# A change to a kernel

A Trainium2 kernel in raw Bass. Each change is traced through the code before it is run; then its result is given, and at the end why.

## The inputs

From the reference program:

~~~python
kernel_name = 'mk_adaln_d1_jaxref_r4_3edea1'
~~~

The reference program's inputs, by name, type and shape:

~~~text
L0_attn_x: float32 [8, 1024, 256]
L0_attn_Wq: float32 [256, 256]
L0_attn_bq: float32 [256]
L0_attn_Wk: float32 [256, 256]
L0_attn_bk: float32 [256]
L0_attn_Wv: float32 [256, 256]
L0_attn_bv: float32 [256]
L0_attn_Wp: float32 [256, 256]
L0_attn_bp: float32 [256]
L0_ffn_wqkv: float32 [2, 256, 1536]
L0_ffn_q_scale: float32 [2, 64]
L0_ffn_k_scale: float32 [2, 64]
L0_ffn_wo: float32 [2, 512, 256]
L0_ffn_ln_g: float32 [2, 256]
L0_ffn_ln_b: float32 [2, 256]
L0_ffn_w1: float32 [2, 256, 1364]
L0_ffn_b1: float32 [2, 1364]
L0_ffn_w2: float32 [2, 682, 256]
L0_ffn_b2: float32 [2, 256]
L0_c: float32 [8, 256]
L0_wmod: float32 [256, 1536]
~~~

## The kernel

This version passes the check below. Parts that the changes do not touch are left out, as marked.

~~~python
from contextlib import ExitStack
import numpy as np
import concourse.bass as bass
from concourse import mybir
F32 = mybir.dt.float32
F32R = mybir.dt.float32r
BF16 = mybir.dt.bfloat16
I32 = mybir.dt.int32
ALU = mybir.AluOpType
ACT = mybir.ActivationFunctionType
AX = mybir.AxisListType
P = 128
B, T, C = 8, 1024, 256
TB = T // P
CK = C // P
# ... lines 16 to 19 left out
G1 = H1 // 4
# ... lines 21 to 77 left out
class Signal:
    def __init__(self, sems, nc, name, per, by=1):
        self.sem, self.per, self.by, self.seen = sems.enter_context(nc.semaphore(name)), per, by, 0
        sems.signals.append(self)
    def at(self, i, n):
        return i * (self.per * self.by) + ((self.per + n) * self.by + 1)
    def before(self, i, n):
        return self.at(i, n - self.per)
class Chain(Signal):
    def start(self, eng, i):
        self.eng, self.i, self.seen = eng, i, 0
    def step(self, ins):
# ... lines 90 to 94 left out
def seed_rsqrt(eng, chain, y, v):
    bits_y, bits_v = y.bitcast(I32), v.bitcast(I32)
    chain.step(eng.tensor_scalar(bits_y, bits_v, 1, None, ALU.logical_shift_right))
    chain.step(eng.tensor_scalar(bits_y, bits_y, -1, 0x5f3759df, ALU.mult, ALU.add))
def newton_rsqrt(eng, chain, y, v, tmp):
    chain.step(eng.tensor_tensor(tmp, y, y, ALU.mult))
    chain.step(eng.scalar_tensor_tensor(out=tmp, in0=tmp, scalar=-0.5, in1=v, op0=ALU.mult, op1=ALU.mult))
    return eng.scalar_tensor_tensor(out=y, in0=tmp, scalar=1.5, in1=y, op0=ALU.add, op1=ALU.mult)
def modulation_stage(nc, sems, c_in, wmod, mod_dram):
    with ExitStack() as ctx:
        sb = lambda name, shape, dt=F32: ctx.enter_context(nc.sbuf_tensor(name, shape, dt))
# ... lines 106 to 126 left out
        stored = sems.enter_context(nc.semaphore("m_stored"))
        steps = Chain(sems, nc, "m_steps", 9)
        prime(nc, sems.signals)
        block = ctx.enter_context(nc.Block())
        @block.sync
        def _(sp):
# ... lines 133 to 135 left out
            sp.dma_start(mod_dram, mod[:, :, :]).then_inc(stored, 16)
            sp.wait_ge(stored, 16)
        @block.gpsimd
# ... lines 139 to 143 left out
        @block.scalar
# ... lines 145 to 147 left out
        @block.tensor
# ... lines 149 to 161 left out
        @block.vector
        def _(dve):
            steps.start(dve, 0)
            dve.wait_ge(exp_done, 1)
            steps.step(dve.tensor_scalar(grown[:, :], grown[:, :], 1.0, None, ALU.add))
            steps.step(dve.reciprocal(grown[:, :], grown[:, :]))
# ... lines 168 to 172 left out
            steps.step(dve.tensor_copy(mod[:, :, :], raw))
            scales, gates = mod[:, 1:5:3, :], mod[:, 2:6:3, :]
            steps.step(dve.tensor_scalar(scales, scales, 1.0, None, ALU.add))
            steps.step(dve.scalar_tensor_tensor(out=size[:, :, :], in0=gates, scalar=-1.0, in1=gates,
                                                op0=ALU.mult, op1=ALU.max))
            steps.step(dve.tensor_scalar(size[:, :, :], size[:, :, :], 0.25, None, ALU.max))
            steps.step(dve.tensor_scalar(sign[:, :, :], gates, 0.0, 2.0, ALU.is_ge, ALU.mult))
            steps.step(dve.tensor_scalar(sign[:, :, :], sign[:, :, :], 1.0, None, ALU.subtract))
            steps.step(dve.tensor_tensor(gates, size[:, :, :], sign[:, :, :], ALU.mult))
# ... lines 182 to 186 left out
NSTEP = len(STEPS1)
LAST = G1 - 1
DIAGONALS = [n for n, (half, s) in enumerate(STEPS1) if s >= 4 * half]
NDIAGONAL = len(DIAGONALS)
SCALE_PIECES = 16
SCALED = 12
# ... lines 193 to 199 stand in the diff
    before = sum(k for other, k in plan.items() if place(other) < place(at))
    return range(before, before + plan.get(at, 0))
UNIT_AT = ((5, 1), (3, 0), (2, 0), (0, 0), (5, 0), (4, 0), (1, 0), (4, 1), (7, 1), (7, 0), (6, 1), (6, 0))
UNITS = [(t, piece, pair) for t, piece in UNIT_AT for pair in range(2)]
assert sorted(UNIT_AT) == [(t, piece) for t in range(TB) for piece in range(t // 4 + 1)]
NUNIT = len(UNITS)
PER_STEP = NUNIT // NSTEP
UNIT_LEAD = 4
def units_at(g, n):
    k = PER_STEP * (n + UNIT_LEAD)
    group, k = (g + 1, k) if k < NUNIT else (g + 2, k - NUNIT)
    return [(group % G1, k + j, group // G1) for j in range(PER_STEP)]
# ... lines 212 to 223 stand in the diff
    units = [(("u", group, k), ahead + later) for group, k, later in units_at(g, n) if mode != "closing" or later == 0]
    fills = [(("s", g, n, 0), ahead)] + units[:1] + [(("s", g, n, 1), ahead)] + units[1:]
    if mode == "body":
        fills += [(what, ahead if g == 0 else 1) for what in PREP_AT.get((g, n), [])]
        fills += [(what, 0) for what in AFTER_AT.get((g, n), [])]
    return fills
def fill_orders():
    in_order = lambda table: [what for at in sorted(table, key=lambda at: ((at[0] - 1) % G1, at[1])) for what in table[at]]
    later_groups = [(g, n) for g in range(1, G1) for n in range(NSTEP)]
    body = [x for g, n in later_groups for x in step_fills(g, n, 0, "body")]
    body += [x for n in range(NSTEP) for x in step_fills(0, n, 1, "body")]
    lead = [(what, 0) for what in in_order(PREP_AT)] + [(("u", 0, k), 0) for k in range(NUNIT)]
    lead += [(("u", 1, k), 0) for k in range(PER_STEP * UNIT_LEAD)]
    lead += [x for n in range(NSTEP) for x in step_fills(0, n, 0, "lead")]
    closing = [x for g, n in later_groups for x in step_fills(g, n, 0, "closing")]
# ... lines 239 to 244 stand in the diff
    groups_first = lambda what: (what[1], what[2:]) if what[0] in "su" else (0, ())
    seen, counts = {}, {}
# ... lines 247 to 252 left out
def fills_before():
    before = {}
    for mode, order in ORDERS.items():
        last = {} if mode == "lead" else {SLOT_OF[what]: (what, at - 1) for what, at in ORDERS["body"]}
        for what, at in order:
            before[mode, what] = last.get(SLOT_OF[what])
            last[SLOT_OF[what]] = (what, at)
    return before
FILL_BEFORE = fills_before()
def attention_stage(nc, sems, x_in, w_in, b_in, mod_dram, x1_dram, f_dram, parts_unused, max_unused, turns):
    with ExitStack() as ctx:
        sb = lambda name, shape, dt=F32: ctx.enter_context(nc.sbuf_tensor(name, shape, dt))
        ps = lambda name, shape, dt=F32: ctx.enter_context(nc.psum_tensor(name, shape, dt))
        sig = lambda name, per, by=1: Signal(sems, nc, name, per, by)
        plain = lambda name: sems.enter_context(nc.semaphore(name))
        NW = 4
        NT = len(TERMS_Q)
        parts_dram = [nc.dram_tensor(f"a_parts_{n}", (2, C, T), F32, kind="Internal").ap() for n in "qk"]
# ... lines 271 to 287 left out
        for name in ("x", "f"):
            norms[name] = dict(stats=sb(f"a_{name}_stats", [P, TB, 6]), aggr=sb(f"a_{name}_aggr", [P, TB, 2]),
                               rstd=sb(f"a_{name}_rstd", [P, TB]), var=sb(f"a_{name}_var", [P, TB]),
# ... lines 291 to 301 stand in the diff
        nm = sb("a_nm", [P, 2, 2, TB])
        m_part = sb("a_m_part", [4 * TB, 2, P], F32R)
# ... lines 304 to 315 left out
        x_loaded = sig("a_x_loaded", 1, 16)
        mod_in_loaded = sig("a_mod_in_loaded", 1, 16)
        x_var = sig("a_x_var", 1)
        x_seeded = sig("a_x_seeded", 1)
        x_rstd = sig("a_x_rstd", 1)
        x_scaled = sig("a_x_scaled", SCALED)
        h_ready = sig("a_h_ready", 1)
        full = {key: sig(f"a_{key[0]}_full{key[1]}", n) for key, n in FILLS_OF.items()}
        read = {key: sig(f"a_{key[0]}_read{key[1]}", n) for key, n in FILLS_OF.items()}
# ... lines 325 to 331 stand in the diff
        max_turned = sig("a_max_turned", G1)
        max_hi = sig("a_max_hi", G1)
        max_taken = sig("a_max_taken", G1)
        NMAX = 4
        max_loaded = [sig(f"a_max_loaded{g}", NMAX, 16) for g in range(G1)]
        mod_loaded = sig("a_mod_loaded", 1, 16)
        xr_loaded = sig("a_xr_loaded", 1, 16)
        cleared = sig("a_cleared", 2 * G1 * NDIAGONAL)
        values_met = sig("a_values_met", G1 * NSTEP)
        out_read = sig("a_out_read", 2 * G1)
        out_turned = sig("a_out_turned", 2 * G1)
        out_taken = sig("a_out_taken", 2 * G1)
        yT_hi = sig("a_yT_hi", CK)
        gated = sig("a_gated", 4)
        biased = sig("a_biased", 1)
        x1_done = sig("a_x1_done", 2)
        f_var = sig("a_f_var", 1)
        f_seeded = sig("a_f_seeded", 1)
        f_rstd = sig("a_f_rstd", 1)
        f_scaled = sig("a_f_scaled", SCALED)
        f_done = sig("a_f_done", 1)
        x1_stored = sig("a_x1_stored", 1, 16)
        f_stored = sig("a_f_stored", 1, 16)
# ... lines 355 to 358 left out
        dve_steps = Chain(sems, nc, "a_dve_steps", 2 * NORM_STEPS + 2 * G1)
# ... lines 360 to 363 left out
        block = ctx.enter_context(nc.Block())
# ... lines 365 to 367 left out
        def run(eng, program):
            program("lead", 0)
# ... lines 370 to 372 left out
        def groups(mode, i):
            if mode == "lead":
                return [(0, 0)]
            later_groups = [(g, i) for g in range(1, G1)]
# ... lines 377 to 382 stand in the diff
        def _(sp):
            sp.dma_start(xl[:, :, :], rows_of(x_in, 0)).then_inc(x_loaded.sem, 16)
# ... lines 385 to 392 left out
            def load_x(a, at):
                _, turned, _, k = slot_of(("xT", CK - 1))
                sp.wait_ge(turned.sem, turned.at(a - 1, k + 1))
                sp.dma_start(xl[:, :, :], rows_of(x_in, at)).then_inc(x_loaded.sem, 16)
# ... lines 397 to 409 stand in the diff
                            .rearrange("(p r d) t -> r d p t", r=2, d=D1)
                        for r in range(2):
                            to = st[64 * r + j * D1:64 * r + (j + 1) * D1, 2 * g:2 * g + 2, :]
                            sp.dma_start(to.bitcast(F32), rows[r]).then_inc(stacks_loaded[g].sem, 16)
            def scores_are_met(g, i):
                sp.wait_ge(values_met.sem, values_met.at(i, g * NSTEP))
# ... lines 416 to 433 left out
            def begin_next(a):
                load_x(a + 2, (a + 2) % turns)
# ... lines 436 to 446 stand in the diff
                pass_maxima(0, a + 1)
                scores_are_met(4, a)
# ... lines 449 to 457 left out
            store_parts(0, 0)
            store_parts(1, 0)
# ... lines 460 to 462 left out
            store_parts(2, 0)
            store_parts(3, 0)
            for g in range(1, G1):
# ... lines 466 to 482 left out
        @block.gpsimd
        def _(pool):
# ... lines 485 to 497 left out
            for r in range(2):
                rows = slice(64 * r, 64 * r + 64)
# ... lines 500 to 508 left out
            def modulate(dst, src, name, shift, scale, scaled, done, k, a):
                aggr, rstd = norms[name]["aggr"], norms[name]["rstd"]
                ts = slice(2 * (k % 4), 2 * (k % 4) + 2)
# ... lines 512 to 515 left out
                elif k < SCALED:
# ... lines 517 to 519 left out
                else:
                    pool.wait_ge(scaled.sem, scaled.at(a, SCALED))
                    ins = pool.tensor_tensor(dst[:, ts, :], dst[:, ts, :], shift.broadcast_to([P, 2, C]), ALU.add)
# ... lines 523 to 528 left out
            def modulate_f(k, a):
                modulate(f_t, x1, "f", modb[:, 1:2, :], modb[:, 2:3, :], f_scaled, f_done, k, a)
            def clear_future(g, n, a):
# ... lines 532 to 538 stand in the diff
                if q == 0:
                    pool_steps.start(pool, i)
                    pool.wait_ge(mod_loaded.sem, mod_loaded.at(i, 1))
                    pool.wait_ge(xr_loaded.sem, xr_loaded.at(i, 1))
                    pool_steps.step(pool.tensor_tensor(gate_bp[:, 0, :], modb[:, 0, :], b_p[:, :], ALU.mult))
                    pool_steps.end()
                ts = slice(2 * q, 2 * q + 2)
                ins = pool.tensor_tensor(x1[:, ts, :], x1[:, ts, :], gate_bp[:, :, :].broadcast_to([P, 2, C]), ALU.add)
                if q == 3:
                    ins.then_inc(biased.sem, 1)
            def add_rows(q, i):
                pool.wait_ge(biased.sem, biased.at(i, 1))
                pool.wait_ge(gated.sem, gated.at(i, 2 * (q // 2) + 2))
                ts = slice(2 * q, 2 * q + 2)
                ins = pool.tensor_tensor(x1[:, ts, :], x1[:, ts, :], f_t[:, ts, :], ALU.add)
                if q % 2:
                    ins.then_inc(x1_done.sem, 1)
            def program(mode, i):
                if mode == "lead":
                    for k in range(SCALE_PIECES):
                        modulate_x(k, 1)
                for g, a in groups(mode, i):
                    for n in range(NSTEP):
# ... lines 562 to 566 left out
                        if mode != "lead":
                            for q in BIAS_AT.get((g, n), ()):
                                add_bias(q, i)
                        if mode == "body":
                            for k in pieces_at(X_AT, (g, n)):
                                modulate_x(k, i + 2)
                            for q in ROWS_AT.get((g, n), ()):
                                add_rows(q, i)
                if mode == "closing":
# ... lines 576 to 582 left out
                    pool.tensor_tensor(rows, rows, modb[:, 1:2, :].broadcast_to(shape), ALU.add).then_inc(end_done, 1)
            pool.sem_inc(x_scaled.sem, SCALED)
            run(pool, program)
        def inverse_root(act, chain, name, a):
            n = norms[name]
            act.wait_ge(var_of[name].sem, var_of[name].at(a, 1))
            chain.step(act.activation(n["log"][:, :], n["var"][:, :], ACT.Ln))
            act.activation(n["rstd"][:, :], n["log"][:, :], ACT.Exp, scale=-0.5).then_inc(seeded_of[name].sem, 1)
        @block.scalar
        def _(act):
# ... lines 593 to 598 left out
            def program(mode, i):
                chain = act_lead_steps if mode == "lead" else act_steps
                chain.start(act, 0 if mode == "lead" else i)
# ... lines 602 to 604 left out
                    act.activation(h_hi[:, what[1], :], slot[:, :], ACT.Copy).then_inc(done.sem, 1)
                def qk_high(what, a):
                    _, m, half = what
# ... lines 608 to 619 stand in the diff
                    step = g * NSTEP + n
# ... lines 621 to 629 stand in the diff
                    act.wait_ge(values_met.sem, values_met.at(a, g * NSTEP + (NSTEP if half else 4)))
                    act.wait_ge(out_turned.sem, out_turned.at(a, 2 * g + half))
                    act.activation(o_un[:, :], outp[:, :], ACT.Copy).then_inc(out_read.sem, 1)
                def maxima_high(g, a):
                    act.wait_ge(max_turned.sem, max_turned.at(a, g + 1))
                    for other in range(G1):
# ... lines 636 to 638 left out
                if mode == "lead":
# ... lines 640 to 642 left out
                    for m in MATRICES:
                        for half in range(2):
                            qk_high(("qk", m, half), 0)
# ... lines 646 to 660 stand in the diff
                                    high(what, xT_hi, i + 1)
                                elif what[0] == "qk":
                                    qk_high(what, i + 1)
                            for what in AFTER_AT.get((g, n), []):
                                if what[0] == "yT":
# ... lines 666 to 672 left out
                if mode == "closing":
                    copy_output(LAST, 1, i)
                    for c in range(CK):
                        high(("yT", c), yT_hi, i)
                    inverse_root(act, chain, "f", i)
            run(act, program)
        @block.tensor
        def _(pe):
            pe.wait_ge(const_made, 13)
            pe.wait_ge(lo_split, 1)
            def program(mode, i):
                def fill(what, a):
                    slot, filled, _, _ = slot_of(what)
                    before = FILL_BEFORE[mode, what]
                    if before is not None:
                        other, at = before
# ... lines 689 to 699 left out
                def three(out, lhs, rhs, first, last):
                    for j, (a, b) in enumerate(((0, 0), (0, 1), (1, 0))):
                        mm = pe.matmul(out, lhs[a], rhs[b], start=(first and j == 0), stop=(last and j == 2))
                    return mm
                def project_tokens(what, w, a):
                    slot, filled = fill(what, a)
                    for t in range(2):
                        tok = slice((2 * what[1] + t) * P, (2 * what[1] + t + 1) * P)
# ... lines 708 to 711 left out
                def project_qk(what, a):
# ... lines 713 to 717 left out
                    w, col = m // CK, slice((m % CK) * P, (m % CK + 1) * P)
                    tok = slice(512 * half, 512 * half + 512)
# ... lines 720 to 723 left out
                def prepare(what, a):
# ... lines 725 to 728 left out
                    elif what[0] == "qk":
# ... lines 730 to 732 left out
                def finish(what, a):
                    if what[0] == "yT":
                        if what[1] == 0:
                            pe.wait_ge(out_taken.sem, out_taken.at(a, 2 * G1))
                        turn_chunk(what, y, a)
                    else:
                        if what[1] == 0:
                            for c in range(CK):
                                read_of(("yT", c), a)
                        project_tokens(what, 3, a)
                def add_mask(slot, at, mask, spans):
                    for part, (lo, hi) in enumerate(spans):
                        for r in range(2):
                            rows = slice(64 * r, 64 * r + 64)
                            mm = pe.matmul(slot[:, 512 * r + at + lo:512 * r + at + hi], ident_h[rows, part, :],
                                           mask[rows, part, lo:hi], start=False, stop=(part == 1))
                    return mm
                def first_pass(g, k, a):
                    t, piece, pair = UNITS[k]
                    if k == 0:
                        pe.wait_ge(stacks_loaded[g].sem, stacks_loaded[g].at(a, 4 * NT))
                    slot, filled = fill(("u", g, k), a)
                    cols = min(512, (t + 1) * P - 512 * piece)
                    diagonal = piece == t // 4
                    for r in range(2):
                        rows = slice(64 * r, 64 * r + UROWS)
                        mm = pe.matmul(slot[:, 512 * r:512 * r + cols], q_st[rows, 2 * g + pair, t * P:(t + 1) * P],
                                       k_st[rows, 2 * g + pair, 512 * piece:512 * piece + cols],
                                       start=True, stop=not diagonal)
                    if diagonal:
                        mm = add_mask(slot, cols - P, mask_ts, ((0, P), (64, P)))
                    mm.then_inc(filled.sem, 1)
                def turn_maxima(g, a):
                    pe.wait_ge(nm_done.sem, nm_done.at(a, g + 1))
                    if mode != "lead" or g:
                        taken_g, taken_a = ((g - 1) % G1, a - (g == 0))
# ... lines 769 to 771 left out
                def scores(g, n, pair, a):
                    half, s = STEPS1[n]
                    lo = max(512 * half, P * s)
                    cols = 512 * (half + 1) - lo
                    slot, filled = fill(("s", g, n, pair), a)
                    for r in range(2):
                        rows = slice(64 * r, 64 * r + MROWS)
                        mm = pe.matmul(slot[:, 512 * r:512 * r + cols], k_st[rows, 2 * g + pair, s * P:(s + 1) * P],
                                       q_st[rows, 2 * g + pair, lo:lo + cols], start=True, stop=True)
                    mm.then_inc(filled.sem, 1)
                def meet_values(g, n, a):
                    half, s = STEPS1[n]
                    lo = max(512 * half, P * s) - 512 * half
                    for pair in range(2):
                        read_of(("s", g, n, pair), a)
                    if n in DIAGONALS:
                        pe.wait_ge(cleared.sem, cleared.at(a, 2 * (g * NDIAGONAL + DIAGONALS.index(n)) + 2))
                    if g == 0 and s % 2 == 0 and s >= 4 * half:
                        read_of(("v", s // 2), a)
                    if s == 0:
# ... lines 792 to 798 stand in the diff
                    pe.wait_ge(out_read.sem, out_read.at(a, 2 * g + half + 1))
                    pe.wait_ge(out_taken.sem, out_taken.at(a, 2 * g + half))
                    pe.wait_ge(max_taken.sem, max_taken.at(taken_a, taken_g + 1))
                    for t in range(4):
                        mm = pe.transpose(misc[:, t * P:(t + 1) * P], o_un[:, t * P:(t + 1) * P], ident[:, :])
                    mm.then_inc(out_turned.sem, 1)
                if mode == "lead":
                    for at in sorted(PREP_AT, key=lambda at: ((at[0] - 1) % G1, at[1])):
# ... lines 807 to 813 left out
                for g, a in groups(mode, i):
                    nxt, nxt_a = (g + 1) % G1, a + (g + 1) // G1
                    pe.wait_ge(max_loaded[g].sem, max_loaded[g].at(a, NMAX))
                    for n in range(NSTEP):
# ... lines 818 to 833 stand in the diff
                        if mode == "body":
                            for what in PREP_AT.get((g, n), []):
                                prepare(what, i + 1)
                            for what in AFTER_AT.get((g, n), []):
                                finish(what, i)
# ... lines 839 to 845 stand in the diff
                            finish(what, i)
            run(pe, program)
        @block.vector
        def _(dve):
            def program(mode, i):
                chain = lead_steps if mode == "lead" else dve_steps
                chain.start(dve, 0 if mode == "lead" else i)
                step = chain.step
# ... lines 854 to 857 left out
                def variances(name):
# ... lines 859 to 862 left out
                    step(ins)
                    dve.tensor_scalar(n["var"][:, :], n["aggr"][:, :, 1], LN_EPS, None, ALU.add)\
# ... lines 865 to 881 left out
                       .then_inc(back.sem, 1)
                def qk_low(what, a):
# ... lines 884 to 894 stand in the diff
                    dve.sem_inc(qk_split.sem, 1)
                def take_values(what, a):
                    slot, filled, back, k = slot_of(what)
                    dve.wait_ge(filled.sem, filled.at(a, k + 1))
                    dve.tensor_tensor(v_t[:, 2 * what[1]:2 * what[1] + 2, :, 0:D1],
                                      slot[:, 0:2 * C].rearrange("p (t h d) -> p t h d", t=2, d=D1),
                                      b_v[:, :, :].rearrange("p o (h d) -> p o h d", d=D1)
                                      .broadcast_to([P, 2, H1, D1]), ALU.add).then_inc(back.sem, 1)
                def reduce_unit(g, k, a):
                    t, piece, pair = UNITS[k]
                    slot, filled, back, n = slot_of(("u", g, k))
                    cols = min(512, (t + 1) * P - 512 * piece)
                    dve.wait_ge(filled.sem, filled.at(a, n + 1))
                    dve.reduce_max(mx[:, g % 2, :, pair, piece, t:t + 1],
                                   slot[:, :].rearrange("p (r c) -> p r c", r=2)[:, :, 0:cols], AX.X)\
# ... lines 910 to 921 left out
                def divide_output(g, half, a):
                    dve.wait_ge(out_turned.sem, out_turned.at(a, 2 * g + half + 1))
                    o = misc[:, :].rearrange("p (t h d) -> p t h d", t=4, h=4)
                    step(dve.reciprocal(o_rec[:, :, :], o[:, :, :, D1]))
# ... lines 926 to 929 left out
                def gate(what, a):
                    slot, filled, back, k = slot_of(what)
                    ts = slice(2 * what[1], 2 * what[1] + 2)
# ... lines 933 to 944 left out
                def finish(what, a):
                    if what[0] == "yT":
# ... lines 947 to 949 left out
                def x_statistics(a):
                    dve.wait_ge(x_loaded.sem, x_loaded.at(a, 1))
                    step(statistics("x", xl, range(TB)))
                    variances("x")
                if mode == "lead":
# ... lines 955 to 960 left out
                    step(normalise(xl, xl, "x", range(TB)))
                    dve.wait_ge(mod_in_loaded.sem, mod_in_loaded.at(0, 1))
                    step(dve.tensor_tensor(xl[:, :, :], xl[:, :, :], mod_in[:, 1:2, :].broadcast_to([P, TB, C]),
                                           ALU.mult))
                    dve.tensor_tensor(xl[:, :, :], xl[:, :, :], mod_in[:, 0:1, :].broadcast_to([P, TB, C]),
                                      ALU.add).then_inc(h_ready.sem, 1)
                    for c in range(CK):
                        low(("xT", c), xT_hi, 0)
                    for m in MATRICES:
# ... lines 970 to 984 left out
                for g, a in groups(mode, i):
                    nxt, nxt_a = (g + 1) % G1, a + (g + 1) // G1
                    for n in range(NSTEP):
                        units = [(group, k, a + later) for group, k, later in units_at(g, n)
# ... lines 989 to 997 stand in the diff
                        for group, k, at in units[1:]:
                            reduce_unit(group, k, at)
                        if n == NSTEP - 1 - UNIT_LEAD and has_maxima(mode, g):
                            maxima(nxt, nxt_a)
                        if mode == "body":
                            for what in PREP_AT.get((g, n), []):
                                if what[0] == "xT":
                                    low(what, xT_hi, i + 1)
                                elif what[0] == "qk":
# ... lines 1007 to 1009 left out
                            for what in AFTER_AT.get((g, n), []):
                                finish(what, i)
                            if g == 2 and n < TB:
# ... lines 1013 to 1015 left out
                                if n == TB - 1:
                                    step(ins)
# ... lines 1018 to 1023 left out
                            if (g, n) == (0, 10):
                                step(x1_statistics(1, i))
# ... lines 1026 to 1028 left out
                if mode == "closing":
                    divide_output(LAST, 1, i)
                    for at in sorted(AFTER_AT):
                        for what in AFTER_AT[at]:
# ... lines 1033 to 1035 left out
                    dve.tensor_tensor(x1[:, 4:TB, :], x1[:, 4:TB, :], f_t[:, 4:TB, :], ALU.add)\
                        .then_inc(x1_done.sem, 1)
                    dve.wait_ge(x1_done.sem, x1_done.at(i, 2))
                    step(statistics("f", x1, range(TB)))
# ... lines 1040 to 1043 left out
                    step(normalise(f_t, x1, "f", range(END)))
                    step(dve.tensor_tensor(f_t[:, 0:END, :], f_t[:, 0:END, :],
                                           modb[:, 2:3, :].broadcast_to([P, END, C]), ALU.mult))
                    dve.tensor_tensor(f_t[:, 0:END, :], f_t[:, 0:END, :], modb[:, 1:2, :].broadcast_to([P, END, C]),
                                      ALU.add).then_inc(end_done, 1)
# ... lines 1049 to 1052 left out
NWIN = T // WIN
# ... lines 1054 to 1065 left out
K_RING = 3
HALVES = 2
SPW = 2
SPS = SPW * NWIN
PPS = 2
FIRST = -4
TURN_AT, MEET_AT, OUT_AT = 1, 2, 3
# ... lines 1073 to 1079 left out
def key_slots(w):
    slots = [u % K_RING for _, u in key_blocks(w)]
    return slice(slots[0], slots[-1] + 1, max(slots[-1] - slots[0], 1))
def rotary_tables():
    f = np.float32
    half = np.arange(0, D2, 2, dtype=f)
    freqs = np.arange(T, dtype=f)[:, None] * (f(1.0) / f(10000.0) ** (half / f(D2)))[None, :]
    base = (half + f(0.4 * D2)) / f(1.4 * D2)
    scale = base[None, :] ** ((np.arange(T, dtype=f) - f(T // 2)) / f(WIN // 2))[:, None]
# ... lines 1089 to 1108 left out
        half = {0: 0, 8: 1}.get(s)
# ... lines 1110 to 1149 left out
def reached(eng, sem, n, by=1):
    if n > 0:
        eng.wait_ge(sem, n * by)
class Steps:
    def __init__(self, eng, sem):
        self.eng, self.sem, self.n = eng, sem, 0
    def step(self, ins):
# ... lines 1157 to 1159 left out
def layers_stage(nc, sems, pre, f_in, f_out, tables, weights, mod_dram, x1_dram, turns):
    with ExitStack() as ctx:
        sb = lambda name, shape, dt=F32: ctx.enter_context(nc.sbuf_tensor(f"{pre}_{name}", shape, dt))
        ps = lambda name, shape, dt=F32: ctx.enter_context(nc.psum_tensor(f"{pre}_{name}", shape, dt))
        plain = lambda name: sems.enter_context(nc.semaphore(f"{pre}_{name}"))
# ... lines 1165 to 1203 left out
        e_t = sb("e_t", [P, PPS, 4, WIN])
# ... lines 1205 to 1221 left out
        values_met = plain("values_met")
# ... lines 1223 to 1266 left out
        block = ctx.enter_context(nc.Block())
# ... lines 1268 to 1294 left out
        for n, at in ((0, 4), (1, 6)):
# ... lines 1296 to 1411 left out
        def _(pool):
# ... lines 1413 to 1450 left out
            def share_out(h, j):
                lo = WIN if h // SPW % NWIN == 0 else 0
                pool.wait_ge(share_done, PPS * h + j + 1)
                weights = e[:, h % 2, j, :, lo:]
                pool.tensor_tensor(weights, weights, share[:, h % SPS, 2 * j:2 * j + 2].unsqueeze(2)
                                   .broadcast_to([P, 2, 2 * WIN - lo]), ALU.mult).then_inc(e_done, 1)
# ... lines 1457 to 1472 left out
            def finish(u):
# ... lines 1474 to 1480 left out
                pool.tensor_tensor(rows, rows, x1_l[:, :, :], ALU.add).then_inc(finished, 1)
# ... lines 1482 to 1507 left out
        def _(act):
# ... lines 1509 to 1546 left out
            def exponentials(h, j):
                lo = WIN if h // SPW % NWIN == 0 else 0
                for hh in range(2):
                    at = 2 * j + hh
                    act.wait_ge(tops_done, 2 * PPS * h + at + 1)
                    weights = e[:, h % 2, j, hh, lo:]
                    ins = act.activation(weights, weights, ACT.Exp, scale=-1.0, bias=bias[:, h % SPS, at:at + 1],
                                         accum_out=total[:, h % SPS, at:at + 1])
                ins.then_inc(exp_done, 1)
            def take_turned(h, j):
                act.wait_ge(et_full, PPS * h + j + 1)
                reached(act, values_met, h)
                lo = 1 if h // SPW % NWIN == 0 else 0
# ... lines 1560 to 1562 left out
            def values_hi(w):
                act.wait_ge(values_met, SPW * (w + 1))
# ... lines 1565 to 1596 left out
            for g in frame.range:
                h, before = frame.half(g), frame.half(g - TURN_AT)
# ... lines 1599 to 1653 left out
        def _(pe):
# ... lines 1655 to 1696 left out
            def scores(h):
# ... lines 1698 to 1704 left out
                lo = WIN if w % NWIN == 0 else 0
# ... lines 1706 to 1723 left out
            def meet_values(h):
                w = h // SPW
                pe.wait_ge(et_read, PPS * (h + 1))
                if h % SPW == 0:
                    reached(pe, ot_read, w)
                    taken(pe, ("v", w))
                first = 1 if w % NWIN == 0 else 0
                for j in range(PPS):
                    p = PPS * (h % SPW) + j
                    for hh in range(2):
                        for b, u in key_blocks(w):
                            mm = pe.matmul(bank["ot"][D2 * hh:D2 * (hh + 1), p * WIN:(p + 1) * WIN],
                                           v[:, u % 3, 2 * p + hh, :], e_t[:, j, 2 * hh + b, :],
                                           start=(b == first), stop=(b == 1))
                mm.then_inc(values_met, 1)
# ... lines 1739 to 1772 left out
            for g in frame.range:
# ... lines 1774 to 1777 left out
                before = frame.half(g - TURN_AT)
# ... lines 1779 to 1821 left out
        def _(dve):
            def split_lo(name, n):
                dve.wait_ge(hi_split, n + 1)
                raw, hi, lo = pieces[name][2:5]
                dve.tensor_tensor(lo, raw, hi.bitcast(F32), ALU.subtract).then_inc(lo_split, 1)
            dve.wait_ge(const_made, n_const)
            steps = Steps(dve, dve_steps)
            step = steps.step
            def rows_lo(i, half, c):
                src, back = filled(dve, ("fT", i, half, c))
                dve.wait_ge(f_hi, CK * (2 * i + half) + c + 1)
                cols = slice(1 + 512 * half, 513 + 512 * half)
# ... lines 1834 to 1853 left out
            def nearer_norms(w):
# ... lines 1855 to 1858 left out
                dve.scalar_tensor_tensor(out=inv[:, t, :], in0=inv_tmp[:, :], scalar=1.5, in1=inv[:, t, :],
                                         op0=ALU.add, op1=ALU.mult).then_inc(inv_done, 1)
            def row_tops(h):
# ... lines 1862 to 1865 left out
                lo = WIN if w % NWIN == 0 else 0
# ... lines 1867 to 1879 left out
            def query_lo(w):
                src, back = filled(dve, ("qT", w))
                dve.wait_ge(q_hi, w + 1)
                hi, lo = (x[:, w % 2, :, :].rearrange("p a t -> p (a t)") for x in q_p)
                dve.tensor_tensor(lo, src[:, :], hi.bitcast(F32), ALU.subtract).then_inc(back, 1)
            def key_lo(w):
                src, back = filled(dve, ("kT", w))
                dve.wait_ge(k_hi, w + 1)
                hi, lo = (x[:, :, w % K_RING, :] for x in k_p)
# ... lines 1889 to 1895 left out
            def add_attention(w):
# ... lines 1897 to 1899 left out
                dve.tensor_tensor(fr[:, t, :], src[:, 0:C], fl[:, t, :], ALU.add).then_inc(back, 1)
# ... lines 1901 to 1908 left out
            def moments(u):
# ... lines 1910 to 1918 left out
                dve.tensor_scalar(var[:, :], aggr[:, :, 1], LN_EPS, None, ALU.add).then_inc(var_done, 1)
# ... lines 1920 to 1936 left out
            def gated_products(u, w, rows):
                dve.wait_ge(bias_loaded, 16 * NBIAS * (u // layer_units + 1))
                for m in range(HK):
                    src, back = filled(dve, ("ag", u, m))
                    dve.wait_ge(gelu_done, HK * u + m + 1)
                    dve.scalar_tensor_tensor(out=ag[:, m, 0, :], in0=src[:, 0:UT], scalar=b1_c[:, 0, m:m + 1],
                                             in1=ag[:, m, 1, :], op0=ALU.add, op1=ALU.mult).then_inc(back, 1)
# ... lines 1944 to 1947 left out
            def add_unit(u):
# ... lines 1949 to 1951 left out
                dve.tensor_tensor(rows, src[:, :], rows, ALU.add).then_inc(back, 1)
# ... lines 1953 to 2046 left out
def kernel(**inputs):
# ... lines 2048 to 2051 left out
    for name in _INS:
        arrays[f"in_{name}"] = np.ascontiguousarray(inputs[name])
        ins[name] = nc.dram_tensor(f"in_{name}", arrays[f"in_{name}"].shape, F32, kind="ExternalInput").ap()
# ... lines 2055 to 2060 left out
~~~

## The check

Each version is built for the chip and then run in the instruction-level simulator with its race detector on. The run must end, and the outputs must be finite and agree with the reference within bounds. A version can fail by a data race, a semaphore race, a deadlock, NaN or inf, wrong values, a read of memory that it has not written, or a refusal by the build. The simulator fills memory that was never written with NaN and refuses most reads of bytes that still belong to an earlier tile.

## Change 1, to the kernel above

~~~diff
--- before.py
+++ after.py
@@ -193,7 +193,7 @@
 F_AT = {(1, n): k for n, k in enumerate((1, 1, 1, 1, 3, 3, 3, 3))}
 X_AT = {(3, 4): 3, (3, 5): 3, (3, 6): 3, (3, 7): 2, (0, 2): 1, (0, 4): 2, (0, 5): 2}
 BIAS_AT = {(2, 5): (0,), (2, 6): (1,), (2, 7): (2, 3)}
-ROWS_AT = {(0, 6): (0, 1), (0, 8): (2,), (0, 9): (3,)}
+ROWS_AT = {(0, 7): (0, 1), (0, 9): (2, 3)}
 assert sum(F_AT.values()) == sum(X_AT.values()) == SCALE_PIECES
 def pieces_at(plan, at):
     place = lambda at: ((at[0] - 1) % G1, at[1])
@@ -212,12 +212,12 @@
 PREP_AT = {(1, 0): [("xT", 0), ("xT", 1)]}
 for _n, (_m, _half) in enumerate((m, half) for m in (0, CK, 1, CK + 1) for half in range(2)):
     PREP_AT[1, 1 + _n] = [("qk", _m, _half)]
-for _q, _at in enumerate(((3, 7), (3, 9), (3, 10), (0, 0))):
+for _q, _at in enumerate(((3, 7), (3, 9), (3, 11), (0, 1))):
     PREP_AT[_at] = [("v", _q)]
 MATRICES = (0, CK, 1, CK + 1)
-AFTER_AT = {(0, 3): [("yT", 0), ("yT", 1)]}
+AFTER_AT = {(0, 4): [("yT", 0), ("yT", 1)]}
 for _q in range(4):
-    AFTER_AT[0, 4 + _q] = [("wp", _q)]
+    AFTER_AT[0, 5 + _q] = [("wp", _q)]
 def stream_of(what):
     return {"s": "s", "u": "u", "xT": "prep", "qk": "prep", "v": "prep", "yT": "after", "wp": "after"}[what[0]]
 def step_fills(g, n, ahead, mode):
@@ -239,6 +239,7 @@
     closing += [(what, 0) for what in in_order(AFTER_AT)]
     return {"lead": lead, "body": body, "closing": closing}
 NSLOT = 3
+LAG = 2
 ORDERS = fill_orders()
 SLOT_OF = {what: n % NSLOT for n, (what, _) in enumerate(ORDERS["body"])}
 def fill_counts():
@@ -291,11 +292,11 @@
                                log=sb(f"a_{name}_log", [P, TB]), tmp=sb(f"a_{name}_tmp", [P, TB]))
         h_hi = sb("a_h_hi", [P, CK, T], F32R)
         h_lo = sb("a_h_lo", [P, CK, T], F32R)
-        qk_p = sb("a_qk_p", [P, 2, 2, T], F32R)
+        qk_p = sb("a_qk_p", [P, 2, 2, T // 2], F32R)
         q_st = sb("a_q_st", [P, H1 // 2, T], F32R)
         k_st = sb("a_k_st", [P, H1 // 2, T], F32R)
         v_t = sb("a_v_t", [P, TB, H1, VW])
-        e_t = sb("a_e_t", [P, 2, 4, 512])
+        e_t = sb("a_e_t", [P, LAG + 1, 4, 512])
         w_raw = e_t[:, :, :, :].rearrange("p a b (c n) -> p (a b c) n", n=C)[:, 0:CK * NW, :]\
             .rearrange("p (k w) n -> p k w n", k=CK)
         mx = sb("a_mx", [P, 2, 2, 2, 2, TB])
@@ -325,7 +326,7 @@
         xT_hi = sig("a_xT_hi", CK)
         qk_hi = sig("a_qk_hi", 4 * CK)
         qk_split = sig("a_qk_split", 4 * CK)
-        parts_stored = [sig(f"a_parts_stored{n}", CK, 16) for n in range(2)]
+        parts_stored = [sig(f"a_parts_stored{n}", 2 * CK, 16) for n in range(2)]
         stacks_free = sig("a_stacks_free", LAST)
         stacks_loaded = [sig(f"a_stacks_loaded{g}", 4 * NT, 16) for g in range(G1)]
         nm_done = sig("a_nm_done", G1)
@@ -377,6 +378,10 @@
             return later_groups + ([(0, i + 1)] if mode == "body" else [])
         def has_maxima(mode, g):
             return mode != "closing" or g < LAST
+        def staged(j, half, a):
+            if a == 0 and j % 2:
+                return e_t[:, LAG, 2 * half:2 * half + 2, :].bitcast(F32R)
+            return qk_p[:, half, :, :]
         rows_of = lambda dram, i: dram[i].rearrange("(t p) c -> p t c", p=P)
         mod_rows = lambda i, lo, hi: mod_dram[i, lo:hi, :].rearrange("r c -> (r c)").partition_broadcast(P)
         @block.sync
@@ -397,13 +402,15 @@
                 sp.dma_start(mod_in[:, :, :].rearrange("p r c -> p (r c)"), mod_rows(at, 0, 2))\
                   .then_inc(mod_in_loaded.sem, 16)
             def store_parts(j, a):
-                m, stored = MATRICES[j], parts_stored[j % 2]
-                sp.wait_ge(qk_split.sem, qk_split.at(a, 2 * j + 2))
-                sp.dma_start(parts_dram[m // CK][:, (m % CK) * P:(m % CK + 1) * P, :].rearrange("j p t -> p j t"),
-                             qk_p[:, j % 2, :, :].bitcast(F32)).then_inc(stored.sem, 16)
+                m = MATRICES[j]
+                for half in range(2):
+                    sp.wait_ge(qk_split.sem, qk_split.at(a, 2 * j + half + 1))
+                    sp.dma_start(parts_dram[m // CK][:, (m % CK) * P:(m % CK + 1) * P, 512 * half:512 * half + 512]
+                                 .rearrange("j p t -> p j t"), staged(j, half, a).bitcast(F32))\
+                      .then_inc(parts_stored[half].sem, 16)
             def load_stacks(g, a):
                 for n in range(2):
-                    sp.wait_ge(parts_stored[n].sem, parts_stored[n].at(a, 1 + g // (G1 // CK)))
+                    sp.wait_ge(parts_stored[n].sem, parts_stored[n].at(a, 2 * (1 + g // (G1 // CK))))
                 for st, terms, w in ((q_st, TERMS_Q, 0), (k_st, TERMS_K, 1)):
                     for j, part in enumerate(terms):
                         rows = parts_dram[w][part, 4 * g * D1:(4 * g + 4) * D1, :]\
@@ -436,11 +443,11 @@
                 store_parts(0, a + 1)
                 store_parts(1, a + 1)
                 load_stacks(0, a + 1)
+                store_parts(2, a + 1)
+                store_parts(3, a + 1)
             def later_groups(a, last=False):
                 scores_are_met(2, a)
                 load_stacks(1, a + 1)
-                store_parts(2, a + 1)
-                store_parts(3, a + 1)
                 pass_maxima(3, a)
                 scores_are_met(3, a)
                 load_stacks(2, a + 1)
@@ -532,7 +539,7 @@
                 for pair in range(2):
                     _, _, back, k = slot_of(("s", g, n, pair))
                     pool.wait_ge(back.sem, back.at(a, k + 1))
-                    block = e_t[:, (g * NSTEP + n) % 2, 2 * pair:2 * pair + 2, 0:P]
+                    block = e_t[:, (g * NSTEP + n) % (LAG + 1), 2 * pair:2 * pair + 2, 0:P]
                     pool.affine_select(out=block, in_=block, compare_op=ALU.is_ge, fill=0.0, base=0,
                                        pattern=[[0, 2], [1, P]], channel_multiplier=-1).then_inc(cleared.sem, 1)
             def add_bias(q, i):
@@ -608,12 +615,10 @@
                     j = MATRICES.index(m)
                     slot, filled, _, k = slot_of(what)
                     act.wait_ge(filled.sem, filled.at(a, k + 1))
-                    if half == 0:
-                        stored = parts_stored[j % 2]
-                        act.wait_ge(stored.sem, stored.at(a, j // 2))
-                        if j == 0:
-                            act.wait_ge(stacks_loaded[LAST].sem, stacks_loaded[LAST].at(a, 0))
-                    act.activation(qk_p[:, j % 2, 0, 512 * half:512 * half + 512], slot[:, 0:512], ACT.Identity,
+                    act.wait_ge(parts_stored[half].sem, parts_stored[half].at(a, max(j - 1, 0) if a == 0 else j))
+                    if (j, half) == (0, 0):
+                        act.wait_ge(stacks_loaded[LAST].sem, stacks_loaded[LAST].at(a, 0))
+                    act.activation(staged(j, half, a)[:, 0, :], slot[:, 0:512], ACT.Identity,
                                    bias=b_qk[:, m // CK, m % CK:m % CK + 1]).then_inc(qk_hi.sem, 1)
                 def exponentials(g, n, pair, a):
                     half, s = STEPS1[n]
@@ -621,9 +626,9 @@
                     slot, filled, back, k = slot_of(("s", g, n, pair))
                     act.wait_ge(filled.sem, filled.at(a, k + 1))
                     if pair == 0:
-                        act.wait_ge(values_met.sem, values_met.at(a, step - 1))
+                        act.wait_ge(values_met.sem, values_met.at(a, step - LAG))
                     cols = 512 * (half + 1) - max(512 * half, P * s)
-                    act.activation(e_t[:, step % 2, 2 * pair:2 * pair + 2, 0:cols],
+                    act.activation(e_t[:, step % (LAG + 1), 2 * pair:2 * pair + 2, 0:cols],
                                    slot[:, :].rearrange("p (h t) -> p h t", h=2)[:, :, 0:cols],
                                    ACT.Exp).then_inc(back.sem, 1)
                 def copy_output(g, half, a):
@@ -646,15 +651,17 @@
                     inverse_root(act, chain, "x", 1)
                     maxima_high(0, 0)
                     act.wait_ge(lo_split, 1)
+                    for stored in parts_stored:
+                        act.wait_ge(stored.sem, stored.at(0, 2 * CK))
                 for g, a in groups(mode, i):
                     nxt, nxt_a = (g + 1) % G1, a + (g + 1) // G1
                     for n in range(NSTEP):
-                        for pair in range(2):
-                            exponentials(g, n, pair, a)
-                        if n == 0 and mode != "lead":
+                        exponentials(g, n, 0, a)
+                        if n == LAG - 1 and mode != "lead":
                             copy_output((g - 1) % G1, 1, a - (g == 0))
-                        if n == 4:
+                        if n == LAG + 3:
                             copy_output(g, 0, a)
+                        exponentials(g, n, 1, a)
                         if mode == "body":
                             for what in PREP_AT.get((g, n), []):
                                 if what[0] == "xT":
@@ -792,7 +799,7 @@
                         pe.wait_ge(out_read.sem, out_read.at(a, 2 * g + half))
                     for h in range(4):
                         mm = pe.matmul(outp[32 * h:32 * h + VW, lo:512], v_t[:, s, 4 * g + h, :],
-                                       e_t[:, (g * NSTEP + n) % 2, h, 0:512 - lo],
+                                       e_t[:, (g * NSTEP + n) % (LAG + 1), h, 0:512 - lo],
                                        start=(s == 0), stop=(s == 4 * half + 3))
                     mm.then_inc(values_met.sem, 1)
                 def turn_output(g, half, a, taken_g, taken_a):
@@ -818,16 +825,16 @@
                         units = [(group, k, a + later) for group, k, later in units_at(g, n)
                                  if mode != "closing" or later == 0]
                         scores(g, n, 0, a)
+                        if n >= LAG:
+                            meet_values(g, n - LAG, a)
+                        elif mode != "lead":
+                            meet_values((g - 1) % G1, n - LAG + NSTEP, a - (g == 0))
+                        if n == LAG and mode != "lead":
+                            turn_output((g - 1) % G1, 1, a - (g == 0), g, a)
+                        if n == LAG + 4:
+                            turn_output(g, 0, a, g, a)
                         for group, k, at in units[:1]:
                             first_pass(group, k, at)
-                        if n > 0:
-                            meet_values(g, n - 1, a)
-                        elif mode != "lead":
-                            meet_values((g - 1) % G1, NSTEP - 1, a - (g == 0))
-                        if n == 1 and mode != "lead":
-                            turn_output((g - 1) % G1, 1, a - (g == 0), g, a)
-                        if n == 5:
-                            turn_output(g, 0, a, g, a)
                         scores(g, n, 1, a)
                         for group, k, at in units[1:]:
                             first_pass(group, k, at)
@@ -839,7 +846,8 @@
                         if n == 8 and has_maxima(mode, g):
                             turn_maxima(nxt, nxt_a)
                 if mode == "closing":
-                    meet_values(LAST, NSTEP - 1, i)
+                    for n in range(NSTEP - LAG, NSTEP):
+                        meet_values(LAST, n, i)
                     turn_output(LAST, 1, i, LAST, i)
                     for at in sorted(AFTER_AT):
                         for what in AFTER_AT[at]:
@@ -884,11 +892,10 @@
                     _, m, half = what
                     j = MATRICES.index(m)
                     slot, _, back, _ = slot_of(what)
-                    cols = slice(512 * half, 512 * half + 512)
                     dve.wait_ge(qk_hi.sem, qk_hi.at(a, 2 * j + half + 1))
-                    dve.scalar_tensor_tensor(out=qk_p[:, j % 2, 1, cols], in0=slot[:, 0:512],
+                    dve.scalar_tensor_tensor(out=staged(j, half, a)[:, 1, :], in0=slot[:, 0:512],
                                              scalar=b_qk[:, m // CK, m % CK:m % CK + 1],
-                                             in1=qk_p[:, j % 2, 0, cols].bitcast(F32), op0=ALU.add,
+                                             in1=staged(j, half, a)[:, 0, :].bitcast(F32), op0=ALU.add,
                                              op1=ALU.subtract).then_inc(back.sem, 1)
                     name, k = (stream_of(what), SLOT_OF[what]), COUNT_OF[what]
                     dve.wait_ge(read[name].sem, read[name].at(a, k + 1))
@@ -989,9 +996,9 @@
                                  if mode != "closing" or later == 0]
                         for group, k, at in units[:1]:
                             reduce_unit(group, k, at)
-                        if n == 2 and mode != "lead":
+                        if n == LAG + 1 and mode != "lead":
                             divide_output((g - 1) % G1, 1, a - (g == 0))
-                        if n == 6:
+                        if n == LAG + 5:
                             divide_output(g, 0, a)
                         if n == 9 and has_maxima(mode, g):
                             maxima_low(nxt, nxt_a)
~~~

### Trace

1. Hunks, in order:
- `ROWS_AT`, the "v" entries of `PREP_AT`, and `AFTER_AT` move one or two steps later. `LAG = 2` is new.
- `qk_p` is halved in its last dimension. `e_t` grows from 2 to 3 slots.
- `parts_stored[n]` goes from `CK` to `2 * CK` per turn, and n now means half.
- `staged` is new: `qk_p[:, half]`, or `e_t` slot 2 for odd j in turn 0.
- `store_parts` issues one DMA per half. `load_stacks` waits for doubled counts. `begin_next` takes over stores 2 and 3.
- `affine_select`, `exponentials` and `meet_values` index `e_t` modulo 3.
- `qk_high` has new waits on `parts_stored`, and the lead a final wait on both.
- Output copies, turns and divides shift by one step. The closing meets two steps.
- `qk_low` writes through `staged`.

2. Sizes. `CK` is 2. `G1` is 4, because `scores_are_met(4, a)` closes the groups. `NSTEP` is 12: 4 steps in half 0 and 8 in half 1. `qk_p` drops from 2·2·1024·4 = 16384 to 8192 bytes per partition. `e_t` rises from 2·4·512·4 = 16384 to 24576. The sum is unchanged, so space is no issue.

3. Does `staged` collide with `w_raw`, which also lives in `e_t`? `w_raw` takes `[:, 0:CK*NW, :]`, or 8 pieces of 256 floats = 8192 bytes, exactly slot 0. `staged` for odd j uses slot 2, heads 0:2 or 2:4, shape [P, 2, 512]. The bytes are disjoint. The shape equals that of `qk_p[:, half, :, :]`, and the bitcast is between 4-byte types. Both engines may write SBUF.

4. Ring of three on `e_t`. Step 48 of one turn follows step 47 as slot 0 after slot 2, since 48 is a multiple of 3. `exponentials` for step s waits for `values_met.at(a, s - 2)`, which means steps up to s−3 are met, exactly the previous user of slot s % 3. For s = 0 of turn 1 it needs 46 met in turn 0, the last being step 45, slot 0. The pool's clear and PE's read use the same modulus. Pair 1 follows pair 0 on the same engine. This closes.

5. Could the shifted order deadlock? At n = 1 of a later group PE issues `scores(g,1,0)`, then meets step 11 of the previous group. ACT at n = 1 runs `exponentials(g,1,0)`, then `copy_output(prev,1)`, which waits for that meeting. PE's turn and `meet_values(g,0)`, which waits for `out_read`, come at n = 2. For half 0, step 3 is met at n = 5, ACT copies at `n == LAG + 3` = 5, and step 4 is met at n = 6 with its turn afterwards. DVE divides at 3 and 7, before `turn_maxima` at 8. Closing meets 10 and 11, then turns. No cycle appears.

6. Moved values: does `v_t` get overwritten while the old turn reads it? Tokens 4 and 5 in the last group belong to steps 8 and 9, met at n = 10 and 11; ("v",2) is prepared at (3,11), after PE issued that meeting. Tokens 6 and 7 are steps 10 and 11, met at (0,0) and (0,1); ("v",3) comes at (0,1), again after. The Trainium skill's TensorE page says matmuls start and complete in program order, so DVE's wait on the later fill covers the reads. New uses of v3 begin at step 10, and `read_of(("v", s // 2), a)` guards them.

7. Moved tail. ("yT") runs at (0,4), after DVE's divide at n = 3. ("wp",1) is at (0,6) and rows 0, 1 at (0,7); ("wp",3) is at (0,8) and rows 2, 3 at (0,9). The statistics at (0,10) follow. `add_rows` still waits for `gated`. Nothing circular.

8. Stores in later turns. For a ≥ 1, `qk_high` waits for `parts_stored[half].at(a, j)`: all j earlier stores of this turn and everything before. Store j can only be issued after `qk_split` of j, which follows this write. No other DMA on that semaphore is in flight when the wait passes, so the count is exact.

9. Do earlier stores 2 and 3 overwrite `parts_dram` still being loaded for turn a? The matmul for j = 2 is at (1,5). PE's unit k = 0 of group 2 came at (0,8) and waited for `stacks_loaded[2]`. Group 3 is covered by ACT's wait on `stacks_loaded[LAST].at(a, 0)` before j = 0. Both precede the stores through PE, ACT and DVE. This closes.

10. Stores in turn 0. `qk_high` waits for `max(j - 1, 0)`: 0, 0, 1, 2 for j = 0 to 3. With per = 4 and by = 16, `at(0, n)` = 64 + 16n + 1, so j = 2, half 0 waits for 81, starting from a primed 65. The intent is that store 0 of half 0 has finished reading `qk_p[:, 0]`.

11. Which DMAs can raise `parts_stored[0]` before that wait? Store (0, half 0) adds 16. Store (1, half 0) also adds 16, and SP issues it after only `qk_split.at(0, 3)`. The calls `store_parts(0, 0)` and `store_parts(1, 0)` are adjacent, with no wait on `parts_stored` between. ACT's j = 1 writes wait for count 0, so nothing delays store 1 until store 0 lands. Both can be in flight on one semaphore.

12. Does the shared SP queue order them? The skill's DMA page says completion is not FIFO per issuing engine, that each participating engine posts its own +1, and that two in-flight DMAs sharing a semaphore let a wait for the first be met partly by the second. So 81 can be reached with, say, 10 from store 0 and 6 from store 1. ACT would then overwrite `qk_p[:, 0, 0, :]` while store 0 still reads it. Half 1 has the same shape on `parts_stored[1]`.

13. Does another wait order ACT's j = 2 write after store 0? ACT waits for `filled` of the slot, which comes from PE; PE's fill depends on slot reads by DVE, not on stores. The `stacks_loaded[LAST]` wait applies only at (0, 0). The omitted SP lines come before or after both stores, so they cannot separate them. Before the change `parts_stored[j % 2]` kept j = 0 and j = 1 on separate semaphores; that separation is gone.

14. For j = 3 the wait is 97, while store 2 may be in flight beside store 1. Whether an omitted `load_stacks(0, 0)` separates those two is among lines 460 to 462; the j = 2 case does not need it. `load_stacks` itself waits for 2, the total of stores 0 and 1. The lead's last wait is for all 4, which is exact and guards slot 2 before `exponentials` writes it.

15. Weighing. The three-slot ring, the shifted schedule and the sizes hold. The turn 0 wait on count 1 with two stores in flight is a wait that different increments can meet, structural on every run and met in the lead. The underlying overwrite of `qk_p` is its consequence, and would be called a data race if named by memory. A semaphore race is the expected first report. The remaining doubt is whether the detector treats two DMAs of one queue as ordered.

Verdict before the run: it fails with a semaphore race (chance of passing: 27 in 100).

### Result

The version failed with a semaphore race.

~~~text
SemaphoreRace: Activation (I-2913) waits for semaphore $152 a_parts_stored0 >= 81, which can be met by SP (I-303) (incremented it to 81) and also by SP (I-307) (incremented it to 97): on hardware the wait may pass after either.
~~~

## Trying a fix

Steps 10 to 12 found this fault: Activation's wait for `a_parts_stored0 >= 81` is the j = 2, half 0 wait, I-303 is store 0 (to 81) and I-307 store 1 (to 97). The wait must count both stores; half 1 shares the line.

~~~diff
--- before.py
+++ after.py
@@ -616,5 +616,5 @@
                     slot, filled, _, k = slot_of(what)
                     act.wait_ge(filled.sem, filled.at(a, k + 1))
-                    act.wait_ge(parts_stored[half].sem, parts_stored[half].at(a, max(j - 1, 0) if a == 0 else j))
+                    act.wait_ge(parts_stored[half].sem, parts_stored[half].at(a, 2 * (j // 2) if a == 0 else j))
                     if (j, half) == (0, 0):
                         act.wait_ge(stacks_loaded[LAST].sem, stacks_loaded[LAST].at(a, 0))
~~~

Turn 0 now waits for 0, 0, 2, 2 stores. At j = 2 both stores in flight are counted. Store 2 needs the split that follows that wait, so its increment comes after the counted ones and j = 3's wait for 97 holds too. Store 1 depends only on j = 1 data, so no deadlock cycle appears. The risk is a second fault hidden behind the first, in the shifted schedule or left-out SP lines. Chance of passing: 77 in 100.

The patched version passed the check.

The run confirms that waiting for both stores removes the race, and no second fault shows; the patched version was not run on a chip. The fault is cured with more order than needed: j = 2 overwrites only what store 0 reads, so its overlap with store 1 in turn 0 is given up. "The wait must count both stores" is therefore too strong: it must while the two stores share a semaphore and can both be in flight, but a semaphore for each would also remove the race. "Store 1 depends only on j = 1 data" is false: SP first passes store 0's `qk_split` waits. Neither needs j = 2.

## Why change 1 failed

The deciding rule is on the Trainium skill's DMA page: with two DMAs in flight on one semaphore, a wait for the first can pass on the second's partial increments. The original kernel's `parts_stored[j % 2]` gave stores 0 and 1 separate semaphores. A chip is exposed too: ACT may overwrite `qk_p[:, 0, 0, :]` while store 0 reads it, sending wrong parts to DRAM (not run).

The trace in hindsight. Step 1's summary of the moved tables is wrong: every entry of `ROWS_AT`, `PREP_AT` and `AFTER_AT` that moves goes one step later, none goes two, and row 3 of `ROWS_AT` and ("v", 0) and ("v", 1) stay where they were; steps 6 and 7 use the right places, and the fault does not depend on it. Steps 10 to 12 decided it. The result settles step 15's doubt for this wait: the checker does not treat the increments of these two DMAs of one queue as ordered. Step 13 leans on left-out fill lines, and step 2's `G1` and `NSTEP` are inferred, since `H1` and `STEPS1` are not printed; neither figure enters the count. Step 14's second suspicion, the j = 3 wait, is not named by the message. The patched version keeps that wait's value but closes the doubt without the left-out lines: store 2 can be issued only after j = 2's wait has counted stores 0 and 1.

To carry over. When a change regroups DMA completions onto fewer or differently indexed semaphores, list for each partial-count wait which DMAs can already be in flight on that semaphore; a count that covers only the first of two can be met with increments of the second, unless these are ordered after the wait or after the increments that it counts.
